# A change to a kernel

A Trainium2 kernel in raw Bass. Each change is traced through the code before it is run; then its result is given, and at the end why.

## The inputs

The reference program's inputs, by name, type and shape:

~~~text
x: float32 [64, 32, 512]
itok_B_0_15: int32 [64]
itok_B_6_15: int32 [64]
itok_Bx16_0_63: int32 [64, 16]
itok_B_207_1644: int32 [64]
L0_cond_weights: float32 [16, 32, 32]
L1_cond_base_weight: float32 [512, 512]
L1_cond_base_bias: float32 [512]
L1_cond_lora_A_w: float32 [32, 16, 512]
L1_cond_lora_B_w: float32 [32, 512, 16]
L2_cond_Wq: float32 [4096, 512]
L2_cond_Wk: float32 [1024, 512]
L2_cond_Wv: float32 [1024, 512]
L2_cond_Wo: float32 [512, 4096]
L2_cond_q_norm_w: float32 [128]
L2_cond_k_norm_w: float32 [128]
L2_cond_k_cache: float32 [64, 32, 8, 128]
L2_cond_v_cache: float32 [64, 32, 8, 128]
L3_cond_weights: float32 [16, 32, 32]
~~~

## The kernel

This version passes the check below. Parts that the changes do not touch are left out, as marked.

~~~python
from contextlib import ExitStack
import concourse.bass as bass
import numpy as np
from concourse import mybir
F32 = mybir.dt.float32
F32R = mybir.dt.float32r
I32 = mybir.dt.int32
ALU = mybir.AluOpType
ACT = mybir.ActivationFunctionType
B, C, T = 64, 32, 512
D, HQ, HK = 128, 32, 8
REP = HQ // HK
PAGES, PSIZE, NPP = 64, 32, 16
L = NPP * PSIZE
RANK, LORAS = 16, 32
CONDS = 16
P = 128
BT = P // C
# ... lines 19 to 25 stand in the diff
NU = B * HK
# ... lines 27 to 34 stand in the diff
TWO_PI = 2.0 * np.pi
C1 = 6.28125
C2 = float(np.float32(1.93500518798828125e-3))
# ... lines 38 to 40 left out
def ge(eng, sem, val):
    if not isinstance(val, int) or val > 0:
        eng.wait_ge(sem, val)
def build(nc, x, cond_row, id_row, bt_row, idx_pages, seq_tok, seq_all, w0, w3, wb, bias,
# ... lines 45 to 47 left out
    with ctx:
        def sb(name, shape, dt=F32):
            return ctx.enter_context(nc.sbuf_tensor(name, shape, dt))
        def rounded(name, region_at, offset, n):
            return nc.alloc_sbuf_tensor_at(name, [P, n], F32R, offset=region_at + 4 * offset)
# ... lines 53 to 70 stand in the diff
            at[0] += n
            assert at[0] <= 2 * KV
# ... lines 73 to 79 left out
        a4 = [inK(BT * HC * RANK).rearrange("p (c n) -> p c n", c=HC) for _ in range(4)]
        b4 = [inK(T) for _ in range(4)]
# ... lines 82 to 88 stand in the diff
        def inC(n):
            at[0] += n
            assert at[0] <= CSZ
            return regC[:, at[0] - n:at[0]]
        def parts(name, n):
            at[0] += n
            assert at[0] <= CSZ
            return rounded(name, atC, at[0] - n, n)[:, :]
# ... lines 97 to 104 left out
        st_sb = [inC(T) for _ in range(2)]
        sq_sb = inC(T)
        qn_sb = qr_sb[0].rearrange("p (k d) -> p k d", k=4)[:, 0:2, :]
        hmask = qr_sb[0][0:BT * RANK, 2 * P:3 * P]
# ... lines 109 to 120 stand in the diff
        ident = sb("ident", [P, P])
        iota = sb("iota", [P, L])
        rowc = sb("rowc", [P, 1])
        seqt = sb("seqt", [P, NT], I32)
        pos = sb("pos", [P, NT])
# ... lines 126 to 138 stand in the diff
        epsc = sb("epsc", [P, 1])
        nmx = sb("nmx", [P, 4])
        rs = sb("rs", [P, 4])
        rinv = sb("rinv", [P, 4])
        hold = sb("hold", [P, 4])
        S = [ctx.enter_context(nc.psum_tensor(f"S{i}", [P, 1024], F32)) for i in range(2)]
        bank4 = [ctx.enter_context(nc.psum_tensor(f"bank{i}", [P, 512], F32)) for i in range(4, 8)]
        bank = [S[0][:, 0:512], S[0][:, 512:1024], S[1][:, 0:512], S[1][:, 512:1024]] + [b[:, :] for b in bank4]
        pTA, pTB, oP, yP = bank[4:8]
        S0 = 512 - 9 * PSIZE
        scores = [S[i][:, S0:S0 + KW] for i in range(2)]
# ... lines 150 to 156 stand in the diff
        s_hmm, s_hT, s_mm1, s_x2 = sem("s_hmm"), sem("s_hT"), sem("s_mm1"), sem("s_x2")
# ... lines 158 to 164 stand in the diff
        s_vp, s_vc = sem("s_vp"), sem("s_vc")
        s_vst = [sem(f"s_vst{i}") for i in range(2)]
# ... lines 167 to 181 stand in the diff
        block = ctx.enter_context(nc.Block())
        @block.sync
        def _(sp):
            SP = [mybir.EngineType.SP]
            for dst, src in ((seqt[:], seq_tok), (invf, invf_c), (rowc[:], row_c), (qn_sb[:, 0, :], qn), (qn_sb[:, 1, :], kn)):
                sp.dma_start(dst, src).then_inc(s_rope_in, 16)
# ... lines 188 to 195 left out
            def load_tile(i, j):
                sp.dma_start(x_sb[j], x[bass.ds(i * 4 + j, 1)].rearrange("a p n -> p (a n)")).then_inc(s_xin[j], 16)
                _, rows = nc.values_load_multi_w_load_instructions(
# ... lines 199 to 210 left out
                    sp.wait_ge(s_mm1, i * 4 - 3 + j)
                    load_tile(i, j)
# ... lines 213 to 219 stand in the diff
            def load_pages(b, par):
                _, pages = nc.values_load_multi_w_load_instructions(
                    btab[0:1, bass.ds(b * NPP, NPP)], engines=SP, min_val=0, max_val=PAGES - 1)
                for n in range(NPP):
                    sp.dma_start(k_sb[par][:, n, :, :].rearrange("p h t -> p (h t)"),
                                 kT_cache[bass.ds(pages[n], 1)].rearrange("a p n -> p (a n)")).then_inc(s_k[par], 16)
            def load_own(b, par):
                sp.dma_start(k_sb[par][:, NPP, :, :].rearrange("p h t -> p (h t)"),
                             qkT_d[bass.ds(b, 1), :, HK:QKB, :].rearrange("a p e n -> p (a e n)")).then_inc(s_k[par], 16)
# ... lines 229 to 235 stand in the diff
            load_pages(0, 0)
            def store_qk(e, t):
                sp.wait_ge(s_qT, e * NT + t + 1)
                sp.dma_start(qkT_d[t * BT:(t + 1) * BT, :, bass.ds(e, 1), :].rearrange("b p a n -> p b (a n)"),
                             st_sb[t % 2].rearrange("p (b n) -> p b n", b=BT)).then_inc(s_qst[t % 2], 16)
            with sp.Fori(0, (QKB - 2) // 2) as ee:
                for k in range(2):
                    e = ee * 2 + k
                    for t in range(NT):
                        store_qk(e, t)
                        if t == NT - LAG:
                            sp.dma_start(w_raw[k],
                                         wqk[bass.ds(e + 2, 1)].rearrange("a p c n -> p (a c n)")).then_inc(s_w, 16)
            with sp.Fori(QKB - 2, QKB) as e:
                for t in range(NT):
                    store_qk(e, t)
            for j in range(2):
# ... lines 253 to 286 stand in the diff
            PL = [mybir.EngineType.Pool]
            pool.wait_ge(s_small, SMALL)
            pool.wait_ge(s_wts, 2 * WTS)
            def pick(i, j):
                ge(pool, s_hmm, i * 4 - 3 + j)
                _, rows = nc.values_load_multi_w_load_instructions(
                    ids[0:1, bass.ds(i * 16 + 4 * j, BT)], engines=PL, min_val=0, max_val=LORAS - 1)
                for b in range(BT):
                    nc.gpsimd.tensor_copy(a4[j][:, :, b * RANK:(b + 1) * RANK],
                                          la_sb[:, bass.ds(rows[b], 1), :].rearrange("p a (c r) -> p (a c) r", c=HC))\
                        .then_inc(s_pick[j], 1)
            for j in range(4):
                pick(0, j)
            with pool.Fori(1, NT // 4) as i:
                for j in range(4):
                    pick(i, j)
# ... lines 303 to 322 stand in the diff
                qv = qr_sb[t % 4].rearrange("p (h d) -> p h d", h=4)
                for lo, hi in ((0, HD), (HD, 0)):
                    nc.gpsimd.tensor_tensor(qv[:, :, lo:lo + HD], t1_sb[t % 2][:, :, lo:lo + HD],
                                            t2_sb[t % 2][:, :, hi:hi + HD], ALU.add).then_inc(s_qr, 1)
            for t in range(NT):
                add_halves(0, t)
            with pool.Fori(1, QKB) as e:
# ... lines 330 to 351 stand in the diff
                _, cs = nc.values_load_multi_w_load_instructions(
                    cond[0:1, bass.ds(tile * BT, BT)], engines=[mybir.EngineType.Activation], min_val=0, max_val=CONDS - 1)
                for b in range(BT):
                    at = slice(b * C, (b + 1) * C)
                    nc.scalar.copy(dst[at, at], table[at, bass.ds(cs[b], 1), :].rearrange("p a d -> p (a d)")).then_inc(done, 1)
            def tile1a(i, last):
                for j in range(4):
                    act.wait_ge(s_tx1, i * 4 + j + 1)
                    nc.scalar.copy(x1T_sb[j], bank[4 + j]).then_inc(s_x1T, 1)
                    if not last:
                        pick(bd0[j], w0_sb, i * 4 + (4 + j), s_pick0[j])
                for j in range(4):
                    act.wait_ge(s_tx2, i * 4 + j + 1)
                    nc.scalar.copy(x2T_hi[:, :, bass.ds((i * 4 + j) * P, P)],
                                   bank[4 + j].rearrange("p (c n) -> p c n", c=HC)).then_inc(s_x2T, 1)
# ... lines 367 to 373 stand in the diff
                if c == 0:
                    act.wait_ge(s_w, 16 * block + 16)
                at = slice(c * T, (c + 1) * T)
                nc.scalar.copy(w_hi[k][:, at], w_raw[k][:, at]).then_inc(s_whi, 1)
# ... lines 378 to 430 left out
            def split_k(n, u, pair):
                b, h = u // HK % 2, u % HK
# ... lines 433 to 462 stand in the diff
                exps(u, u)
# ... lines 464 to 469 stand in the diff
                for u in range(ROT):
# ... lines 471 to 477 stand in the diff
            def link(ins):
                chain[0] += 1
                ins.then_inc(s_dve, 1)
                dve.wait_ge(s_dve, chain[0])
            def tile1a(i):
                for j in range(4):
                    dve.wait_ge(s_mm0, i * 4 + j + 1)
                    nc.vector.tensor_tensor(x1_sb[j], bank[j], x_sb[j], ALU.add).then_inc(s_x1, 1)
# ... lines 486 to 494 left out
            def x2_low(i):
                for j in range(4):
                    at = bass.ds((i * 4 + j) * P, P)
                    dve.wait_ge(s_x2T, i * 4 + j + 1)
                    nc.vector.tensor_tensor(x2T_lo[:, :, at], bank[4 + j].rearrange("p (c n) -> p c n", c=HC),
                                            x2T_hi[:, :, at].bitcast(F32), ALU.subtract).then_inc(s_x2lo, 1)
            def split_w(block, k, c):
                dve.wait_ge(s_whi, block * HC + (c + 1))
                at = slice(c * T, (c + 1) * T)
                nc.vector.tensor_tensor(w_lo[k][:, at], w_raw[k][:, at], w_hi[k][:, at].bitcast(F32), ALU.subtract)\
                    .then_inc(s_wlo, 1)
# ... lines 506 to 512 stand in the diff
            for k in range(2):
                for c in range(HC):
# ... lines 515 to 534 left out
            for c in range(HC):
                split_w(VB, 0, c)
# ... lines 537 to 543 stand in the diff
                for half, sign in ((0, 1.0), (HD, -1.0)):
                    w = qn_sb[:, k, half:half + HD].unsqueeze(1).to_broadcast([P, NT, HD])
                    nc.vector.tensor_tensor(tabs[:, 2 * k, :, half:half + HD], cos3, w, ALU.mult)
                    last = nc.vector.scalar_tensor_tensor(out=tabs[:, 2 * k + 1, :, half:half + HD], in0=sin3, scalar=sign,
# ... lines 548 to 550 left out
            def rotate(e, t, k):
# ... lines 552 to 556 left out
                for m, dst in ((0, t1_sb), (1, t2_sb)):
                    for h in range(4):
                        last = nc.vector.scalar_tensor_tensor(
# ... lines 560 to 574 left out
            def make_mask(b, par):
                nc.vector.tensor_scalar(mask[par][:, 0:L], iota[:], seqf[:, bass.ds(b, 1)], NEG, ALU.is_ge, ALU.mult)\
                    .then_inc(s_mask, 1)
            def split_k(n, u):
# ... lines 579 to 587 stand in the diff
                    dve.wait_ge(s_mask, b + 1)
# ... lines 589 to 636 stand in the diff
                for u in range(ROT):
                    step(g + 1, u, g)
# ... lines 639 to 645 stand in the diff
                for c in range(4):
                    last = nc.tensor.transpose(dst[:, c * P:(c + 1) * P], src[:, c * P:(c + 1) * P], ident[:])
                return last
            def tile1a(i):
# ... lines 650 to 658 left out
                for j in range(4):
                    pe.wait_ge(s_x1T, i * 4 + j + 1)
                    pe.wait_ge(s_pick[j], i * 4 + 4)
                    for c in range(HC):
                        last = nc.tensor.matmul(bank[4 + j][0:BT * RANK, 0:P], a4[j][:, c, :],
# ... lines 664 to 710 left out
            pe.wait_ge(s_vc, VB * NT)
# ... lines 712 to 715 left out
                block_qk(ee * 2 + 1, 1, False)
                block_qk(ee * 2 + 2, 0, False)
# ... lines 718 to 723 stand in the diff
                    for at in halves:
# ... lines 725 to 778 stand in the diff
                for u in range(ROT, UG):
                    step(g, u, None)
                for u in range(ROT):
# ... lines 782 to 790 stand in the diff
    import concourse.bacc as bacc
# ... lines 792 to 798 left out
    arrays = {
# ... lines 800 to 806 left out
        "w0": np.tile(np.asarray(L0_cond_weights).transpose(1, 0, 2), (BT, 1, 1)),
        "w3": np.tile(np.asarray(L3_cond_weights).transpose(1, 0, 2), (BT, 1, 1)),
        "wb": np.asarray(L1_cond_base_weight).reshape(T, HC, P).transpose(2, 1, 0),
        "bias": np.asarray(L1_cond_base_bias).reshape(1, T),
        "lora_a": lora_a,
# ... lines 812 to 818 stand in the diff
        "v_cache": np.asarray(L2_cond_v_cache).reshape(PAGES * PSIZE, HK * D),
        "ident_c": np.eye(P, dtype=np.float32),
        "iota_c": np.tile(np.arange(L, dtype=np.float32), (P, 1)),
        "row_c": (np.arange(P) % C).astype(np.float32).reshape(P, 1),
        "invf_c": np.tile((1.0 / 10000.0 ** (np.arange(0, D, 2) / D)).astype(np.float32), (P, 1)),
# ... lines 824 to 832 left out
~~~

## The check

Each version is built for the chip and then run in the instruction-level simulator with its race detector on. The run must end, and the outputs must be finite and agree with the reference within bounds. A version can fail by a data race, a semaphore race, a deadlock, NaN or inf, wrong values, a read of memory that it has not written, or a refusal by the build. The simulator fills memory that was never written with NaN and refuses most reads of bytes that still belong to an earlier tile. The race detector takes semaphore waits and drains, with what follows from them, as order. Queue order serves between TensorE's matmuls and transposes, except in the row-tile case below; on another engine it does not order a compute instruction's write after an earlier compute instruction's read, whatever the distance. It also counts as data races, when nothing orders them, two engines on one PSUM bank and 32-partition quadrant, reads included; two matmuls from different row tiles of one tiling mode into one bank and quadrant; and two Pool instructions in which different Q7 cores both read or both write the same 16 partitions, the cores being counted from each operand's start partition. A wait on an engine's compute instruction covers its earlier compute instructions. Most reads of SBUF or PSUM bytes last written under another tensor's name are refused, padding included.

## Change 1, to the kernel above

~~~diff
--- before.py
+++ after.py
@@ -19,7 +19,6 @@
 NT = B // BT
 HC = T // P
 KW = (NPP + 1) * PSIZE
-PW = 5 * P
 QKB = HQ // 4 + HK // 4
 VB = HK // 4
 UG = BT * HK
@@ -27,8 +26,10 @@
 SPLIT_AT = 5
 SPLIT_LAG = 4
 LAG = 3
-ROT = 9
-WO_HEADS = [0, 5, 5, 5, 5, 5, 5, 2]
+ROT = 24
+H2 = HQ // 2
+WO_AT = {UG - 2: 0, UG - 1: 2, 0: 4, 1: 6, 2: 8, 3: 11, 4: 14, 5: H2}
+WO_SPLIT = 8
 SCALE = 1.0 / float(np.sqrt(D))
 EPS = 1e-6
 NEG = -1e30
@@ -53,18 +54,27 @@
         def sem(name):
             return ctx.enter_context(nc.semaphore(name))
         qkT_d = nc.dram_tensor("qkT_d", (B, D, QKB, P), F32, kind="Internal").ap()
-        v_d = nc.dram_tensor("v_d", (NT * P, HK * D), F32, kind="Internal").ap()
+        v_d = nc.dram_tensor("v_d", (REP, NT * P, VB, D), F32, kind="Internal").ap()
+        oT_d = nc.dram_tensor("oT_d", (NT, D, BT, T), F32, kind="Internal").ap()
         x2_d = nc.dram_tensor("x2_d", (NT, P, T), F32, kind="Internal").ap()
         atA = -(-nc.sbuf_base // 32) * 32
         regA = sb("regA", [P, HQ * T])
         x2T_hi, x2T_lo = (rounded(f"x2T_{part}", atA, i * HC * NT * P, HC * NT * P)[:, :].rearrange("p (c n) -> p c n", c=HC)
                           for i, part in enumerate(("hi", "lo")))
-        wo_sb = regA[:, :].rearrange("p (h n) -> p h n", h=HQ)
-        KSZ, VSZ = (NPP + 1) * HK * PSIZE, 5 * HK * D
-        KV = KSZ + VSZ
+        WSZ = H2 * T
+        wo_hi, wo_lo = (rounded(f"wo_{part}", atA, i * WSZ, WSZ)[:, :] for i, part in enumerate(("hi", "lo")))
+        wo_raw = regA[:, WSZ:2 * WSZ]
+        KSZ, VSZ, OSZ = (NPP + 1) * HK * PSIZE, 4 * HK * D, VB * D
+        KV = KSZ + VSZ + OSZ
+        atK = -(-nc.sbuf_base // 32) * 32
         regK = sb("regK", [P, 2 * KV])
         k_sb = [regK[:, i * KV:i * KV + KSZ].rearrange("p (s h t) -> p s h t", s=NPP + 1, h=HK) for i in range(2)]
-        v_sb = [regK[:, i * KV + KSZ:(i + 1) * KV].rearrange("p (k n) -> p k n", k=5) for i in range(2)]
+        v_sb = [regK[:, i * KV + KSZ:i * KV + KSZ + VSZ].rearrange("p (k n) -> p k n", k=4) for i in range(2)]
+        vo_sb = [regK[:, i * KV + KSZ + VSZ:(i + 1) * KV] for i in range(2)]
+        wo3_raw = regK[:, 0:WSZ]
+        wo3_lo = rounded("wo3_lo", atK, 0, WSZ)[:, :]
+        o3_raw = [regK[:, KV + i * H2 * P:KV + (i + 1) * H2 * P] for i in range(2)]
+        o3_parts = [rounded(f"o3_{part}", atK, KV + (2 + i) * H2 * P, H2 * P)[:, :] for i, part in enumerate(("hi", "lo"))]
         tabs = regK[:, KV:KV + 4 * NT * D].rearrange("p (k t d) -> p k t d", k=4, t=NT)
         at = [0]
         def inK(n):
@@ -82,7 +92,7 @@
         hT = [inK(P) for _ in range(4)]
         w0_sb = inK(CONDS * C).rearrange("p (k d) -> p k d", k=CONDS)
         la_sb = inK(LORAS * HC * RANK).rearrange("p (k n) -> p k n", k=LORAS)
-        CSZ = 27 * T
+        CSZ = 28 * T
         atC = -(-nc.sbuf_base // 32) * 32
         regC = sb("regC", [P, CSZ])
         at[0] = 0
@@ -109,12 +119,17 @@
         invf, seqi = qr_sb[0][:, 3 * P:3 * P + D // 2], qr_sb[0][:, 3 * P + D // 2:4 * P].bitcast(I32)
         idxi = qr_sb[1][:, 0:B * 4].bitcast(I32)
         at[0] = 0
-        oT = inC(HQ * P).rearrange("p (h n) -> p h n", h=HQ)
-        p_sb = [inC(PW) for _ in range(4)]
-        pT_sb = [inC(PW) for _ in range(2)]
+        oT_hi, oT_lo = (parts(f"oT_{part}", H2 * P) for part in ("hi", "lo"))
+        o3_hi, o3_lo = ((x, y) for x, y in zip((oT_hi, oT_lo), o3_parts))
+        p_sb = [inC(KW) for _ in range(4)]
+        po_sb = [inC(P) for _ in range(2)]
+        pT_sb = [inC(L) for _ in range(2)]
+        pTo_sb = inC(4 * P)
+        ones = inC(P)
+        o_st = inC(T)
         x2r = inC(T)
-        x3_sb = inC(T)
         q_sb = [inC(HK * P) for _ in range(2)]
+        xy = [o_st, x2r]
         k_hi, k_lo, q_hi, q_lo = ([parts(f"{name}{i}", n) for i in range(2)]
                                   for name, n in (("k_hi", KW), ("k_lo", KW), ("q_hi", P), ("q_lo", P)))
         mask = [sb(f"mask{i}", [P, KW]) for i in range(2)]
@@ -126,13 +141,13 @@
         seqf = sb("seqf", [P, B])
         HD = D // 2
         ang, turns, red = (regK[:, KV + (i + 4) * NT * HD:KV + (i + 5) * NT * HD] for i in range(3))
-        idx_all = sb("idx_all", [P, B * 4], I32)
+        idx_all = sb("idx_all", [P, (B + 1) * 4], I32)
         idx = [sb(f"idx{i}", [P, 4], I32) for i in range(4)]
         cond = sb("cond", [1, B], I32)
         ids = sb("ids", [1, B], I32)
         btab = sb("btab", [1, B * NPP], I32)
         w3_sb = sb("w3_sb", [P, CONDS, C])
-        bd3 = sb("bd3", [P, P])
+        bd3 = [pT_sb[i][:, 0:P] for i in range(2)]
         ss = sb("ss", [P, 4, 4])
         sd = sb("sd", [P, 4, 4])
         rstd = sb("rstd", [P, 4, 4])
@@ -150,7 +165,7 @@
         s_small, s_rope_in = sem("s_small"), sem("s_rope_in")
         s_wts = sem("s_wts")
         s_xin = [sem(f"s_xin{j}") for j in range(4)]
-        s_ones, s_zero = sem("s_ones"), sem("s_zero")
+        s_ones, s_zero, s_zero3 = sem("s_ones"), sem("s_zero"), sem("s_zero3")
         s_pick = [sem(f"s_pick{j}") for j in range(4)]
         s_pick0 = [sem(f"s_pick0{j}") for j in range(4)]
         s_mm0, s_x1, s_tx1, s_x1T = sem("s_mm0"), sem("s_x1"), sem("s_tx1"), sem("s_x1T")
@@ -158,7 +173,7 @@
         s_tx2, s_x2T = sem("s_tx2"), sem("s_x2T")
         s_x2st = [sem(f"s_x2st{j}") for j in range(4)]
         s_ang, s_sin, s_tab, s_dve = sem("s_ang"), sem("s_sin"), sem("s_tab"), sem("s_dve")
-        s_vz, s_pad, s_idx0 = sem("s_vz"), sem("s_pad"), sem("s_idx0")
+        s_idx0 = sem("s_idx0")
         s_w, s_whi, s_wlo = sem("s_w"), sem("s_whi"), sem("s_wlo")
         s_x2lo = sem("s_x2lo")
         s_khi, s_klo = sem("s_khi"), sem("s_klo")
@@ -167,15 +182,22 @@
         s_pj, s_ss, s_sd, s_rstd = sem("s_pj"), sem("s_ss"), sem("s_sd"), sem("s_rstd")
         s_rot, s_qr, s_tq, s_qT = sem("s_rot"), sem("s_qr"), sem("s_tq"), sem("s_qT")
         s_qst = [sem(f"s_qst{i}") for i in range(2)]
-        s_wo_in, s_idx = sem("s_wo_in"), sem("s_idx")
+        s_wo_in, s_wohi, s_wolo = sem("s_wo_in"), sem("s_wohi"), sem("s_wolo")
+        s_idx = sem("s_idx")
         s_k = [sem(f"s_k{i}") for i in range(2)]
         s_v = [sem(f"s_v{i}") for i in range(2)]
         s_vs = [sem(f"s_vs{i}") for i in range(2)]
-        s_mask, s_qk, s_mx, s_exp = sem("s_mask"), sem("s_qk"), sem("s_mx"), sem("s_exp")
-        s_ri, s_p, s_ta, s_tb = sem("s_ri"), sem("s_p"), sem("s_ta"), sem("s_tb")
-        s_evA, s_evB, s_pv, s_oev = sem("s_evA"), sem("s_evB"), sem("s_pv"), sem("s_oev")
-        s_wo, s_x3, s_bd3, s_l3 = sem("s_wo"), sem("s_x3"), sem("s_bd3"), sem("s_l3")
-        s_out, s_outst, s_x2r = sem("s_out"), sem("s_outst"), sem("s_x2r")
+        s_qhi, s_qp = sem("s_qhi"), sem("s_qp")
+        s_mask, s_qk, s_mx, s_exp, s_ri, s_p = (sem(f"s_{x}") for x in ("mask", "qk", "mx", "exp", "ri", "p"))
+        s_ta, s_tb, s_evA, s_evB = sem("s_ta"), sem("s_tb"), sem("s_evA"), sem("s_evB")
+        s_pv, s_po = sem("s_pv"), sem("s_po")
+        s_ohi, s_oev, s_ost, s_ostst = sem("s_ohi"), sem("s_oev"), sem("s_ost"), sem("s_ostst")
+        s_wo, s_x2r, s_x2y, s_x2yst = sem("s_wo"), sem("s_x2r"), sem("s_x2y"), sem("s_x2yst")
+        s_o3 = [sem(f"s_o3{i}") for i in range(2)]
+        s_xy = [sem(f"s_xy{i}") for i in range(2)]
+        s_o3hi, s_o3lo, s_wo3, s_x3 = sem("s_o3hi"), sem("s_o3lo"), sem("s_wo3"), sem("s_x3")
+        s_bd3 = [sem(f"s_bd3{i}") for i in range(2)]
+        s_l3, s_out, s_outst = sem("s_l3"), sem("s_out"), sem("s_outst")
         SMALL = 16 * 8
         WTS = 16 * 4
         KLOAD = 16 * (NPP + 2)
@@ -213,7 +235,8 @@
             for j in range(VB):
                 for t in range(NT):
                     sp.wait_ge(s_vc, j * NT + t + 1)
-                    sp.dma_start(v_d[t * P:(t + 1) * P, j * T:(j + 1) * T], st_sb[t % 2]).then_inc(s_vst[t % 2], 16)
+                    sp.dma_start(v_d[:, t * P:(t + 1) * P, j, :].rearrange("r p d -> p r d"),
+                                 st_sb[t % 2].rearrange("p (r d) -> p r d", r=REP)).then_inc(s_vst[t % 2], 16)
                 sp.wait_ge(s_vp, (j + 1) * NT)
                 sp.wait_ge(s_w, 16 * (2 + j))
                 sp.dma_start(w_raw[j], wqk[j].rearrange("p c n -> p (c n)")).then_inc(s_w, 16)
@@ -229,7 +252,9 @@
                 sp.dma_start(q_sb[par][:, :],
                              qkT_d[bass.ds(b, 1), :, 0:HK, :].rearrange("a p e n -> p (a e n)")).then_inc(s_k[par], 16)
             def load_own_v(b, par):
-                sp.dma_start(v_sb[par][0:C, 4, :], v_d[bass.ds(b * C, C), :]).then_inc(s_vs[par], 16)
+                for r in range(REP):
+                    sp.dma_start(vo_sb[par][r * C:(r + 1) * C, :],
+                                 v_d[r, bass.ds(b * C, C), :, :].rearrange("p j d -> p (j d)")).then_inc(s_vs[par], 16)
             sp.wait_ge(s_x2T, NT)
             for j in range(4):
                 sp.wait_ge(s_x2st[j], 16 * (NT // 4))
@@ -253,34 +278,63 @@
                 sp.wait_ge(s_qst[j], 16 * QKB * NT // 2)
                 sp.wait_ge(s_vst[j], 16 * VB * NT // 2)
             load_own(0, 0)
-            sp.wait_ge(s_vz, 1)
             load_own_v(0, 0)
             load_pages(1, 1)
             load_own(1, 1)
-            sp.wait_ge(s_vz, 2)
             load_own_v(1, 1)
-            for h in range(4):
-                sp.dma_start(wo_sb[:, h * 8:(h + 1) * 8, :], wo[:, h * 8:(h + 1) * 8, :]).then_inc(s_wo_in, 16)
+            sp.dma_start(wo_raw, wo[0]).then_inc(s_wo_in, 16)
             def group(g, first, last):
-                for k in range(2 if last else 4):
-                    b = g * 4 + (k + 2)
-                    par = k % 2
-                    sp.wait_ge(s_klo, g * UG + HK * (k + 1))
-                    load_pages(b, par)
-                    load_own(b, par)
-                    sp.wait_ge(s_pv, g * UG + HK * (k + 1))
-                    load_own_v(b, par)
-                    if k == 1 and not first:
-                        sp.wait_ge(s_out, g)
-                        sp.dma_start(out[bass.ds(g - 1, 1)].rearrange("a p n -> p (a n)"), x3_sb).then_inc(s_outst, 16)
-                ge(sp, s_outst, g * 16)
-                sp.dma_start(x2r, x2_d[bass.ds(g, 1)].rearrange("a p n -> p (a n)")).then_inc(s_x2r, 16)
+                for k in range(BT):
+                    b = g * BT + (k + 2)
+                    if not (last and k >= 2):
+                        sp.wait_ge(s_klo, g * UG + HK * (k + 1))
+                        load_pages(b, k % 2)
+                        sp.wait_ge(s_qp, g * UG + HK * (k + 1))
+                        load_own(b, k % 2)
+                        sp.wait_ge(s_po, g * (2 * BT) + 2 * (k + 1))
+                        load_own_v(b, k % 2)
+                    sp.wait_ge(s_ost, g * BT + (k + 1))
+                    sp.dma_start(oT_d[bass.ds(g, 1), :, k, :].rearrange("a p n -> p (a n)"), o_st).then_inc(s_ostst, 16)
+                    if last and k == 2:
+                        sp.wait_ge(s_klo, NU - HK)
+                        sp.wait_ge(s_po, NU // 4 - 2)
+                        sp.dma_start(wo3_raw, wo[1]).then_inc(s_wo_in, 16)
+                    if k == 0 and not first:
+                        sp.wait_ge(s_x2y, g)
+                        sp.dma_start(x2_d[bass.ds(g - 1, 1)].rearrange("a p n -> p (a n)"), x2r).then_inc(s_x2yst, 16)
+                    if k == 1:
+                        ge(sp, s_x2yst, g * 16)
+                        sp.dma_start(x2r, x2_d[bass.ds(g, 1)].rearrange("a p n -> p (a n)")).then_inc(s_x2r, 16)
             group(0, True, False)
             with sp.Fori(1, NT - 1) as g:
                 group(g, False, False)
             group(NT - 1, False, True)
-            sp.wait_ge(s_out, NT)
-            sp.dma_start(out[NT - 1], x3_sb).then_inc(s_outst, 16)
+            sp.wait_ge(s_klo, NU)
+            sp.wait_ge(s_po, NU // 4)
+            sp.wait_ge(s_ostst, 16 * B)
+            def load_o(g, i):
+                sp.dma_start(o3_raw[i], oT_d[bass.ds(g, 1)].rearrange("a p b n -> p (a b n)")).then_inc(s_o3[i], 16)
+            def load_xy(g, i):
+                sp.dma_start(xy[i], x2_d[bass.ds(g, 1)].rearrange("a p n -> p (a n)")).then_inc(s_xy[i], 16)
+            def store_out(g, i):
+                sp.wait_ge(s_out, g + 1)
+                sp.dma_start(out[bass.ds(g, 1)].rearrange("a p n -> p (a n)"), xy[i]).then_inc(s_outst, 16)
+            for i in range(2):
+                load_o(i, i)
+            sp.wait_ge(s_x2y, NT)
+            sp.dma_start(x2_d[NT - 1], x2r).then_inc(s_x2yst, 16)
+            sp.wait_ge(s_x2yst, 16 * NT)
+            for i in range(2):
+                load_xy(i, i)
+            with sp.Fori(0, NT // 2 - 1) as gg:
+                for i in range(2):
+                    sp.wait_ge(s_o3lo, gg * 2 + (i + 1))
+                    load_o(gg * 2 + (i + 2), i)
+                    store_out(gg * 2 + i, i)
+                    sp.wait_ge(s_outst, gg * 32 + (16 * i + 16))
+                    load_xy(gg * 2 + (i + 2), i)
+            for i in range(2):
+                store_out(NT - 2 + i, i)
             sp.wait_ge(s_outst, 16 * NT)
         @block.gpsimd
         def _(pool):
@@ -303,20 +357,19 @@
             pool.wait_ge(s_x2T, NT)
             for j in range(4):
                 pool.wait_ge(s_x2st[j], 16 * (NT // 4))
-            nc.gpsimd.memset(v_sb[0][:, 4, :], 0.0).then_inc(s_vz, 1)
             def next_idx(b, k):
                 nc.gpsimd.tensor_copy(idx[k][:], idx_all[:, bass.ds(b * 4, 4)]).then_inc(s_idx, 1)
-            def gather_v(k, par):
-                for m in range(4):
-                    nc.gpsimd.indirect_dma_start(
-                        out=v_sb[par][:, m, :], out_offset=None, in_=v_cache,
-                        in_offset=bass.IndirectOffsetOnAxis(ap=idx[k][:, m:m + 1], axis=0)).then_inc(s_v[par], 16)
+            def gather_v(k, par, m):
+                nc.gpsimd.indirect_dma_start(
+                    out=v_sb[par][:, m, :], out_offset=None, in_=v_cache,
+                    in_offset=bass.IndirectOffsetOnAxis(ap=idx[k][:, m:m + 1], axis=0)).then_inc(s_v[par], 16)
             pool.wait_ge(s_idx0, 1)
             next_idx(0, 0)
             next_idx(1, 1)
             next_idx(2, 2)
             pool.wait_ge(s_idx, 2)
-            gather_v(0, 0)
+            for m in range(4):
+                gather_v(0, 0, m)
             def add_halves(e, t):
                 pool.wait_ge(s_rot, e * NT + t + 1)
                 ge(pool, s_tq, e * NT + t - 3)
@@ -330,22 +383,47 @@
                 for t in range(NT):
                     add_halves(e, t)
             pool.wait_ge(s_tq, QKB * NT)
-            for i in range(4):
-                nc.gpsimd.memset(p_sb[i][:, KW:PW], 0.0).then_inc(s_pad, 1)
-            nc.gpsimd.memset(v_sb[1][:, 4, :], 0.0).then_inc(s_vz, 1)
-            gather_v(1, 1)
-            def group(g, last):
-                for k in range(2 if last else 4):
-                    b = g * 4 + (k + 2)
-                    pool.wait_ge(s_idx, b + 1)
-                    pool.wait_ge(s_pv, g * UG + HK * (k + 1))
-                    if not (last and k == 1):
+            nc.gpsimd.memset(ones, 1.0).then_inc(s_ones, 1)
+            nc.gpsimd.memset(pTo_sb, 0.0).then_inc(s_ones, 1)
+            pool.wait_ge(s_ones, 6)
+            for m in range(4):
+                gather_v(1, 1, m)
+            def split_q(n, u, pair):
+                b, h = u // HK % 2, u % HK
+                if h == 0:
+                    pool.wait_ge(s_k[b], pair * KLOAD + KLOAD)
+                ge(pool, s_qk, n - 1)
+                q = q_sb[b][:, h * P:(h + 1) * P]
+                nc.gpsimd.tensor_tensor(q_hi[u % 2], q, ones, ALU.mult).then_inc(s_qhi, 1)
+                pool.wait_ge(s_qhi, n + 1)
+                nc.gpsimd.tensor_tensor(q_lo[u % 2], q, q_hi[u % 2].bitcast(F32), ALU.subtract).then_inc(s_qp, 1)
+            def step(g, u):
+                n = g * UG + u
+                fixed = isinstance(n, int)
+                if not (fixed and n + 4 >= NU):
+                    split_q(n + 4, u + 4, g * 2 + (u + 4) // (2 * HK))
+                k, m = (u - 10) // HK, (u - 10) % HK
+                if m < 4 and not (fixed and not 2 <= g * BT + k + 2 < B):
+                    if m == 0:
+                        b = g * BT + (k + 2)
+                        pool.wait_ge(s_idx, b + 1)
+                        pool.wait_ge(s_po, g * (2 * BT) + 2 * (k + 1))
                         next_idx(b + 1, (k + 3) % 4)
-                    gather_v((k + 2) % 4, k % 2)
-            group(0, False)
-            with pool.Fori(1, NT - 1) as g:
-                group(g, False)
-            group(NT - 1, True)
+                    gather_v((k + 2) % 4, k % 2, m)
+            for u in range(4):
+                split_q(u, u, 0)
+            for u in range(ROT):
+                step(0, u)
+            with pool.Fori(0, NT - 1) as g:
+                for u in range(ROT, UG):
+                    step(g, u)
+                for u in range(ROT):
+                    step(g + 1, u)
+            for u in range(ROT, UG):
+                step(NT - 1, u)
+            pool.wait_ge(s_po, NU // 4)
+            for i in range(2):
+                nc.gpsimd.memset(bd3[i], 0.0).then_inc(s_zero3, 1)
         @block.scalar
         def _(act):
             def pick(dst, table, tile, done):
@@ -367,7 +445,7 @@
                     act.dma_start(x2_d[bass.ds(i * 4 + j, 1)].rearrange("a p n -> p (a n)"), x2_sb[j]).then_inc(s_x2st[j], 16)
             act.wait_ge(s_small, SMALL)
             act.wait_ge(s_wts, 2 * WTS)
-            act.wait_ge(s_zero, 5)
+            act.wait_ge(s_zero, 4)
             for j in range(4):
                 pick(bd0[j], w0_sb, j, s_pick0[j])
             def split_w(block, k, c):
@@ -433,30 +511,41 @@
                 if h == 0:
                     act.wait_ge(s_k[b], pair * KLOAD + KLOAD)
                 ge(act, s_qk, n - 1)
-                nc.scalar.copy(k_hi[u % 2].rearrange("p (s t) -> p s t", t=PSIZE), k_sb[b][:, :, h, :])
-                nc.scalar.copy(q_hi[u % 2], q_sb[b][:, h * P:(h + 1) * P]).then_inc(s_khi, 1)
+                nc.scalar.copy(k_hi[u % 2].rearrange("p (s t) -> p s t", t=PSIZE), k_sb[b][:, :, h, :]).then_inc(s_khi, 1)
             def exps(n, u):
                 act.wait_ge(s_mx, n + 1)
-                nc.scalar.activation(p_sb[u % 4][:, 0:KW], p_sb[u % 4][:, 0:KW], ACT.Exp, bias=nmx[:, u % 4:u % 4 + 1],
+                p = p_sb[u % 4]
+                nc.scalar.activation(p, p, ACT.Exp, bias=nmx[:, u % 4:u % 4 + 1],
                                      scale=-1.0, accum_out=rs[:, u % 4:u % 4 + 1]).then_inc(s_exp, 1)
-            def out_head(n, u):
-                act.wait_ge(s_pv, n + 1)
-                b, h = u // HK % BT, u % HK
-                nc.scalar.copy(oT[:, h * REP:(h + 1) * REP, b * C:(b + 1) * C],
-                               oP[:, 0:P].rearrange("p (r s) -> p r s", r=REP)).then_inc(s_oev, 1)
+            def out_heads(g, u):
+                q = (u - 5) // 4
+                act.wait_ge(s_po, g * HK + (q + 1))
+                if q % 2 == 0:
+                    if q == 0:
+                        ge(act, s_wo, g)
+                    b = q // 2
+                    nc.scalar.copy(oT_hi.rearrange("p (r n) -> p r n", n=P)[:, :, b * C:(b + 1) * C],
+                                   oP.rearrange("p (r s) -> p r s", s=C)).then_inc(s_ohi, 1)
+                else:
+                    ge(act, s_ostst, g * (16 * BT) + 16 * (q // 2))
+                    nc.scalar.copy(o_st, oP).then_inc(s_ost, 1)
+            def split_wo(half, h, raw):
+                if h == 0:
+                    act.wait_ge(s_wo_in, 16 * half + 16)
+                at = slice(h * T, (h + 1) * T)
+                nc.scalar.copy(wo_hi[:, at], raw[:, at]).then_inc(s_wohi, 1)
             def step(g, u):
                 n = g * UG + u
-                if not (isinstance(n, int) and n + 4 >= NU):
+                fixed = isinstance(n, int)
+                if not (fixed and n + 4 >= NU):
                     split_k(n + 4, u + 4, g * 2 + (u + 4) // (2 * HK))
                 act.wait_ge(s_ta, n + 1)
                 ge(act, s_pv, n - 1)
-                nc.scalar.copy(pT_sb[u % 2][:, 0:4 * P], pTA).then_inc(s_evA, 1)
-                if not (isinstance(n, int) and n + 2 >= NU):
+                nc.scalar.copy(pT_sb[u % 2], pTA).then_inc(s_evA, 1)
+                if not (fixed and n + 2 >= NU):
                     exps(n + 2, u + 2)
-                if not (isinstance(n, int) and n == 0):
-                    out_head(n - 1, (u - 1) % UG)
-                if u == ROT + 1:
-                    pick(bd3, w3_sb, g, s_bd3)
+                if u % 4 == 1 and not (fixed and n == 1):
+                    out_heads(g, u)
             for u in range(2):
                 split_k(u, u, 0)
             for u in range(2):
@@ -464,6 +553,8 @@
                 split_k(u + 2, u + 2, 0)
             for u in range(ROT):
                 step(0, u)
+                if 0 <= u - WO_SPLIT < H2:
+                    split_wo(0, u - WO_SPLIT, wo_raw)
             with act.Fori(0, NT - 1) as g:
                 for u in range(ROT, UG):
                     step(g, u)
@@ -471,7 +562,23 @@
                     step(g + 1, u)
             for u in range(ROT, UG):
                 step(NT - 1, u)
-            out_head(NU - 1, UG - 1)
+            out_heads(NT - 1, UG + 1)
+            def high(g, i):
+                act.wait_ge(s_o3[i], (g - i) * 8 + 16)
+                ge(act, s_wo3, g - 1)
+                nc.scalar.copy(o3_hi[i].rearrange("p (r b s) -> p b r s", b=BT, s=C),
+                               o3_raw[i].rearrange("p (b r s) -> p b r s", b=BT, s=C)).then_inc(s_o3hi, 1)
+                ge(act, s_l3, g - 1)
+                pick(bd3[i], w3_sb, g, s_bd3[i])
+            act.wait_ge(s_wo, NT)
+            act.wait_ge(s_zero3, 2)
+            high(0, 0)
+            for h in range(H2):
+                split_wo(1, h, wo3_raw)
+            high(1, 1)
+            with act.Fori(1, NT // 2) as gg:
+                for i in range(2):
+                    high(gg * 2 + i, i)
         @block.vector
         def _(dve):
             chain = [0]
@@ -506,7 +613,6 @@
             for j in range(4):
                 nc.vector.memset(bd0[j], 0.0).then_inc(s_zero, 1)
                 nc.vector.memset(hT[j][BT * RANK:BT * RANK + 1, :], 1.0).then_inc(s_ones, 1)
-            nc.vector.memset(bd3[:], 0.0).then_inc(s_zero, 1)
             dve.wait_ge(s_small, SMALL)
             tile1a(0)
             x2_low(0)
@@ -537,7 +643,8 @@
             for i in range(2):
                 nc.vector.memset(mask[i][:, L:KW], 0.0)
             nc.vector.tensor_copy(seqf[:], seqi)
-            nc.vector.tensor_scalar(idx_all[:], idxi, float(PSIZE), rowc[:], ALU.mult, ALU.add).then_inc(s_idx0, 1)
+            nc.vector.memset(idx_all[:, B * 4:], 0.0)
+            nc.vector.tensor_scalar(idx_all[:, 0:B * 4], idxi, float(PSIZE), rowc[:], ALU.mult, ALU.add).then_inc(s_idx0, 1)
             dve.wait_ge(s_sin, 2)
             sin3, cos3 = (trig[k].rearrange("p (t f) -> p t f", t=NT) for k in range(2))
             for k in range(2):
@@ -579,9 +686,7 @@
                 b, h = u // HK % 2, u % HK
                 dve.wait_ge(s_khi, n + 1)
                 nc.vector.tensor_tensor(k_lo[u % 2].rearrange("p (s t) -> p s t", t=PSIZE), k_sb[b][:, :, h, :],
-                                        k_hi[u % 2].rearrange("p (s t) -> p s t", t=PSIZE).bitcast(F32), ALU.subtract)
-                nc.vector.tensor_tensor(q_lo[u % 2], q_sb[b][:, h * P:(h + 1) * P], q_hi[u % 2].bitcast(F32),
-                                        ALU.subtract)\
+                                        k_hi[u % 2].rearrange("p (s t) -> p s t", t=PSIZE).bitcast(F32), ALU.subtract)\
                     .then_inc(s_klo, 1)
             def masked_max(n, u, b):
                 if u % HK == 0:
@@ -589,48 +694,67 @@
                 dve.wait_ge(s_qk, n + 1)
                 nc.vector.memset(hold[:, u % 4:u % 4 + 1], 0.0)
                 nc.vector.tensor_tensor_reduce(
-                    out=p_sb[u % 4][:, 0:KW], in0=scores[u % 2], in1=mask[u // HK % 2][:], scale=-SCALE, scalar=3e38,
+                    out=p_sb[u % 4], in0=scores[u % 2], in1=mask[u // HK % 2][:], scale=-SCALE, scalar=3e38,
                     op0=ALU.add, op1=ALU.min, accum_out=nmx[:, u % 4:u % 4 + 1]).then_inc(s_mx, 1)
-            def normalise(n, u):
+            def inverse(n, u):
                 dve.wait_ge(s_exp, n + 1)
                 nc.vector.reciprocal(rinv[:, u % 4:u % 4 + 1], rs[:, u % 4:u % 4 + 1]).then_inc(s_ri, 1)
+            def normalise(n, u):
                 dve.wait_ge(s_ri, n + 1)
-                nc.vector.tensor_scalar(p_sb[u % 4][:, 0:KW], p_sb[u % 4][:, 0:KW], rinv[:, u % 4:u % 4 + 1], None, ALU.mult)\
-                    .then_inc(s_p, 1)
+                p, j = p_sb[u % 4], u % 4
+                nc.vector.tensor_scalar(po_sb[u // 4 % 2][:, j * C:(j + 1) * C], p[:, L:KW], rinv[:, j:j + 1], None, ALU.mult)
+                nc.vector.tensor_scalar(p[:, 0:L], p[:, 0:L], rinv[:, j:j + 1], None, ALU.mult).then_inc(s_p, 1)
+            def out_low(g, b):
+                dve.wait_ge(s_ohi, g * BT + (b + 1))
+                at = slice(b * C, (b + 1) * C)
+                nc.vector.tensor_tensor(oT_lo.rearrange("p (r n) -> p r n", n=P)[:, :, at], oP.rearrange("p (r s) -> p r s", s=C),
+                                        oT_hi.rearrange("p (r n) -> p r n", n=P)[:, :, at].bitcast(F32), ALU.subtract)\
+                    .then_inc(s_oev, 1)
             def residual(g):
                 dve.wait_ge(s_wo, g + 1)
                 dve.wait_ge(s_x2r, g * 16 + 16)
-                nc.vector.tensor_tensor(x3_sb, yP, x2r, ALU.add).then_inc(s_x3, 1)
-            def finish(g):
-                dve.wait_ge(s_l3, g + 1)
-                nc.vector.tensor_tensor(x3_sb, yP, x3_sb, ALU.add).then_inc(s_out, 1)
+                nc.vector.tensor_tensor(x2r, yP, x2r, ALU.add).then_inc(s_x2y, 1)
+            def split_wo(half, h, lo, raw):
+                dve.wait_ge(s_wohi, half * H2 + h + 1)
+                at = slice(h * T, (h + 1) * T)
+                nc.vector.tensor_tensor(lo[:, at], raw[:, at], wo_hi[:, at].bitcast(F32), ALU.subtract).then_inc(s_wolo, 1)
             def step(g, u, before):
                 n = g * UG + u
-                last = isinstance(n, int)
-                if u % HK == 3 and not (last and n + HK >= NU):
+                fixed = isinstance(n, int)
+                if u % HK == 3 and not (fixed and n + HK >= NU):
                     make_mask(g * BT + (u // HK + 1), (u // HK + 1) % 2)
-                if not (last and n + 2 >= NU):
+                if not (fixed and n + 1 >= NU):
+                    inverse(n + 1, u + 1)
+                if not (fixed and n + 2 >= NU):
                     masked_max(n + 2, u + 2, g * BT + (u + 2) // HK)
-                dve.wait_ge(s_tb, n + 1)
-                ge(dve, s_pv, n - 1)
-                nc.vector.tensor_copy(pT_sb[u % 2][:, 4 * P:PW], pTB[:, 0:P]).then_inc(s_evB, 1)
-                if not (last and n + 1 >= NU):
+                if u % 4 == 3:
+                    dve.wait_ge(s_tb, g * HK + (u // 4 + 1))
+                    ge(dve, s_po, g * HK + u // 4)
+                    for r in range(4):
+                        rows = slice(r * C, (r + 1) * C)
+                        last = nc.vector.tensor_copy(pTo_sb[rows, r * P:(r + 1) * P], pTB[rows, 0:P])
+                    last.then_inc(s_evB, 1)
+                if not (fixed and n + 1 >= NU):
                     normalise(n + 1, u + 1)
-                if not (last and n + 4 >= NU):
+                if not (fixed and n + 4 >= NU):
                     split_k(n + 4, u + 4)
-                if before is not None and u == ROT - 2:
+                if u % HK == 5:
+                    out_low(g, u // HK)
+                if before is not None and u == 6:
                     residual(before)
-                if before is not None and u == ROT - 1:
-                    finish(before)
+            dve.wait_ge(s_ones, 6)
             make_mask(0, 0)
             for u in range(2):
                 split_k(u, u)
             for u in range(2):
                 masked_max(u, u, 0)
                 split_k(u + 2, u + 2)
+            inverse(0, 0)
             normalise(0, 0)
             for u in range(ROT):
                 step(0, u, None)
+                if 0 <= u - WO_SPLIT < H2:
+                    split_wo(0, u - WO_SPLIT, wo_lo, wo_raw)
             with dve.Fori(0, NT - 1) as g:
                 for u in range(ROT, UG):
                     step(g, u, None)
@@ -639,7 +763,32 @@
             for u in range(ROT, UG):
                 step(NT - 1, u, None)
             residual(NT - 1)
-            finish(NT - 1)
+            def low(g, i):
+                dve.wait_ge(s_o3hi, g + 1)
+                nc.vector.tensor_tensor(o3_lo[i].rearrange("p (r b s) -> p b r s", b=BT, s=C),
+                                        o3_raw[i].rearrange("p (b r s) -> p b r s", b=BT, s=C),
+                                        o3_hi[i].rearrange("p (r b s) -> p b r s", b=BT, s=C).bitcast(F32), ALU.subtract)\
+                    .then_inc(s_o3lo, 1)
+            def residual3(g, i):
+                dve.wait_ge(s_wo3, g + 1)
+                dve.wait_ge(s_xy[i], (g - i) * 8 + 16)
+                nc.vector.tensor_tensor(xy[i], bank[i], xy[i], ALU.add).then_inc(s_x3, 1)
+            def finish(g, i):
+                dve.wait_ge(s_l3, g + 1)
+                nc.vector.tensor_tensor(xy[i], bank[2 + i], xy[i], ALU.add).then_inc(s_out, 1)
+            low(0, 0)
+            for h in range(H2):
+                split_wo(1, h, wo3_lo, wo3_raw)
+            low(1, 1)
+            residual3(0, 0)
+            with dve.Fori(0, NT // 2 - 1) as gg:
+                for i in range(2):
+                    low(gg * 2 + (i + 2), i)
+                    residual3(gg * 2 + (i + 1), 1 - i)
+                    finish(gg * 2 + i, i)
+            residual3(NT - 1, 1)
+            for i in range(2):
+                finish(NT - 2 + i, i)
         @block.tensor
         def _(pe):
             def transposes(dst, src):
@@ -718,6 +867,7 @@
             block_qk(QKB - 1, 1, True)
             def score(n, u):
                 pe.wait_ge(s_klo, n + 1)
+                pe.wait_ge(s_qp, n + 1)
                 ge(pe, s_mx, n - 1)
                 halves = (slice(0, 9 * PSIZE), slice(9 * PSIZE, KW))
                 for m, (q, k) in enumerate(((q_hi, k_hi), (q_hi, k_lo), (q_lo, k_hi))):
@@ -725,54 +875,63 @@
                         last = nc.tensor.matmul(scores[u % 2][:, at], q[u % 2], k[u % 2][:, at],
                                                 start=(m == 0), stop=(m == 2))
                 last.then_inc(s_qk, 1)
-            def turn_p(n, u):
+            def turn_p(g, u):
+                n = g * UG + u
                 pe.wait_ge(s_p, n + 1)
                 ge(pe, s_evA, n)
                 transposes(pTA, p_sb[u % 4]).then_inc(s_ta, 1)
-                ge(pe, s_evB, n)
-                nc.tensor.transpose(pTB[:, 0:P], p_sb[u % 4][:, 4 * P:PW], ident[:]).then_inc(s_tb, 1)
-            def values(n, u, pair):
-                b, h = u // HK % 2, u % HK
-                if h == 0:
+                if u % 4 == 3:
+                    ge(pe, s_evB, g * HK + u // 4)
+                    nc.tensor.transpose(pTB[:, 0:P], po_sb[u // 4 % 2], ident[:]).then_inc(s_tb, 1)
+            def values(g, u):
+                n = g * UG + u
+                b, j = u // HK % 2, u % 4
+                if u % HK == 0:
+                    pair = g * 2 + u // (2 * HK)
                     pe.wait_ge(s_v[b], pair * 64 + 64)
-                    pe.wait_ge(s_vs[b], pair * 16 + 16)
+                    ge(pe, s_ost, g * BT + u // HK)
+                elif j == 0:
+                    pe.wait_ge(s_oev, g * BT + (u // HK + 1))
                 pe.wait_ge(s_evA, n + 1)
-                pe.wait_ge(s_evB, n + 1)
-                ge(pe, s_oev, n)
-                for m in range(5):
-                    last = nc.tensor.matmul(oP[:, 0:P], v_sb[b][:, m, h * D:(h + 1) * D], pT_sb[u % 2][:, m * P:(m + 1) * P],
-                                            start=(m == 0), stop=(m == 4))
+                for m in range(4):
+                    last = nc.tensor.matmul(oP[:, j * P:(j + 1) * P], v_sb[b][:, m, u % HK * D:(u % HK + 1) * D],
+                                            pT_sb[u % 2][:, m * P:(m + 1) * P],
+                                            start=(j == 0 and m == 0), stop=False)
                 last.then_inc(s_pv, 1)
+                if j == 3:
+                    if u % HK == 3:
+                        pe.wait_ge(s_vs[b], (g * 2 + u // (2 * HK)) * 64 + 64)
+                    pe.wait_ge(s_evB, g * HK + (u // 4 + 1))
+                    at = u // 4 % 2 * D
+                    nc.tensor.matmul(oP, vo_sb[b][:, at:at + D], pTo_sb, start=False, stop=True).then_inc(s_po, 1)
+            def split_product(dst, o, w, h, first, last):
+                rows, cols = slice(h * P, (h + 1) * P), slice(h * T, (h + 1) * T)
+                for m, (a, c) in enumerate(((0, 0), (0, 1), (1, 0))):
+                    done = nc.tensor.matmul(dst, o[a][:, rows], w[c][:, cols], start=(first and m == 0), stop=(last and m == 2))
+                return done
             def out_proj(g, h0, h1):
                 if h0 == 0:
-                    pe.wait_ge(s_oev, g * UG + UG)
-                    pe.wait_ge(s_wo_in, 64)
+                    pe.wait_ge(s_oev, g * BT + BT)
+                    pe.wait_ge(s_wolo, H2)
                 for h in range(h0, h1):
-                    last = nc.tensor.matmul(yP, oT[:, h, :], wo_sb[:, h, :], start=(h == 0), stop=(h == HQ - 1))
-                if h1 == HQ:
+                    last = split_product(yP, (oT_hi, oT_lo), (wo_hi, wo_lo), h, h == 0, h == H2 - 1)
+                if h1 == H2:
                     last.then_inc(s_wo, 1)
-            def mix3(g):
-                pe.wait_ge(s_x3, g + 1)
-                pe.wait_ge(s_bd3, g * BT + BT)
-                nc.tensor.matmul(yP, bd3[:], x3_sb, start=True, stop=True).then_inc(s_l3, 1)
             def step(g, u, before):
                 n = g * UG + u
                 fixed = isinstance(n, int)
                 if not (fixed and n + 2 >= NU):
                     score(n + 2, u + 2)
-                turn_p(n, u)
-                if before is not None and u < len(WO_HEADS):
-                    h0 = sum(WO_HEADS[:u])
-                    if WO_HEADS[u]:
-                        out_proj(before, h0, h0 + WO_HEADS[u])
-                if before is not None and u == ROT - 1:
-                    mix3(before)
-                if not (fixed and n == 0):
-                    m = (u - 1) % UG
-                    values(n - 1, m, g * 2 + m // (2 * HK) if u else g * 2 - 1)
+                turn_p(g, u)
+                of = g if u >= UG - 2 else before
+                if u in WO_AT and WO_AT[u] < H2 and of is not None:
+                    out_proj(of, WO_AT[u], WO_AT[(u + 1) % UG])
+                if u > 0:
+                    values(g, u - 1)
+                elif not (fixed and n == 0):
+                    values(g - 1, UG - 1)
             score(0, 0)
             score(1, 1)
-            pe.wait_ge(s_pad, 4)
             for u in range(ROT):
                 step(0, u, None)
             with pe.Fori(0, NT - 1) as g:
@@ -782,9 +941,28 @@
                     step(g + 1, u, g)
             for u in range(ROT, UG):
                 step(NT - 1, u, None)
-            values(NU - 1, UG - 1, 2 * NT - 1)
-            out_proj(NT - 1, 0, HQ)
-            mix3(NT - 1)
+            values(NT - 1, UG - 1)
+            out_proj(NT - 1, WO_AT[0], H2)
+            def out_proj3(g, i, first):
+                pe.wait_ge(s_o3lo, g + 1)
+                ge(pe, s_x3, g - 1)
+                for h in range(H2):
+                    if first:
+                        pe.wait_ge(s_wolo, H2 + h + 1)
+                    last = split_product(bank[i], (o3_hi[i], o3_lo[i]), (wo_hi, wo3_lo), h, h == 0, h == H2 - 1)
+                last.then_inc(s_wo3, 1)
+            def mix3(g, i):
+                pe.wait_ge(s_x3, g + 1)
+                pe.wait_ge(s_bd3[i], (g - i) * 2 + BT)
+                nc.tensor.matmul(bank[2 + i], bd3[i], xy[i], start=True, stop=True).then_inc(s_l3, 1)
+            out_proj3(0, 0, True)
+            out_proj3(1, 1, False)
+            mix3(0, 0)
+            with pe.Fori(1, NT // 2) as gg:
+                for i in range(2):
+                    out_proj3(gg * 2 + i, i, False)
+                    mix3(gg * 2 + (i - 1), 1 - i)
+            mix3(NT - 1, 1)
 def kernel(x, itok_B_0_15, itok_B_6_15, itok_Bx16_0_63, itok_B_207_1644, L0_cond_weights, L1_cond_base_weight,
            L1_cond_base_bias, L1_cond_lora_A_w, L1_cond_lora_B_w, L2_cond_Wq, L2_cond_Wk, L2_cond_Wv, L2_cond_Wo,
            L2_cond_q_norm_w, L2_cond_k_norm_w, L2_cond_k_cache, L2_cond_v_cache, L3_cond_weights):
@@ -812,7 +990,7 @@
         "lora_b": np.asarray(L1_cond_lora_B_w).transpose(0, 2, 1),
         "wqk": np.concatenate([blocks(L2_cond_Wq, HK), blocks(L2_cond_Wk, HK // 4)]),
         "wv": blocks(L2_cond_Wv, VB),
-        "wo": np.asarray(L2_cond_Wo).reshape(T, HQ, D).transpose(2, 1, 0),
+        "wo": np.asarray(L2_cond_Wo).reshape(T, 2, H2, D).transpose(1, 3, 2, 0).reshape(2, D, H2 * T),
         "qn": np.repeat(np.asarray(L2_cond_q_norm_w).reshape(1, D), P, axis=0),
         "kn": np.repeat(np.asarray(L2_cond_k_norm_w).reshape(1, D), P, axis=0),
         "kT_cache": np.asarray(L2_cond_k_cache).transpose(0, 3, 2, 1).reshape(PAGES, D, HK * PSIZE),
~~~

### Trace

1. The diff, hunk by hunk.
- Constants: `PW` goes, `ROT` 9→24, `H2`=16, `WO_AT`, `WO_SPLIT`=8. NT=16, UG=32, NU=512, KW=544, L=512.
- DRAM: `v_d` reshaped, `oT_d` added. `regA` now carries `wo_hi`, `wo_lo`, `wo_raw`. `regK` gets `vo_sb`, `wo3_raw`, `wo3_lo`, `o3_raw`, `o3_parts`.
- `CSZ` 27T→28T. `regC` is laid out anew: `oT_hi/lo`, `p_sb`, `po_sb`, `pT_sb`, `pTo_sb`, `ones`, `o_st`, `x2r`.
- `idx_all` widened; `bd3` aliases `pT_sb`; new semaphores.
- Sync: V stores and loads, `group` rewritten, a tail phase.
- Pool: `split_q`, gathers spread over steps, `bd3` memsets.
- Scalar: `out_heads`, `split_wo`, `high`.
- Vector: `inverse`, `out_low`, `residual`, the tail.
- Tensor: `values` fills all of `oP`, split `out_proj`, `out_proj3`, `mix3`.
- Host: `wo` in two halves.

2. Space. KV was 4352+5120=9472 and is now 4352+4096+256=8704, so `regK` shrinks by 6 KiB per partition while `regC` grows by 2 KiB. The new `regC` layout is 4096+2176+256+1024+512+128+512+512+2048+2688=13952 ≤ 14336. `wo3_raw` 8192 ≤ KV. The `o3` parts end at 8704+8192=16896 ≤ 17408. Lines 73 to 79, which feed `assert at[0] <= 2 * KV`, are left out.

3. Names. `wo_raw` (written as `regA`) overlays `wo_lo`. Scalar reads slice h, vector then reads it after `s_wohi` and overwrites it as `wo_lo`; the PE reads `wo_lo` after `s_wolo`≥16. Each slice is read under the name that last wrote it. The `wo[0]` load follows the `s_qst` waits, which follow the projections that read `x2T`.

4. Does the sync loop deadlock? For group g, k=0 sync waits `s_po` 8g+2 and `s_ost` 4g+1, then `s_x2y`≥g, given by `residual` at vector step 6. Scalar `out_heads` at u=17 waits `s_ostst` 64g+16, issued at k=0 before that wait. Keys of batch 2 are needed by `split_k` at step 12; they wait only on `s_klo` 32g+8 (step 3). Values of batch 2 are gathered at pool steps 10 to 13, after `s_po` 8g+2 (PE step 8), and first needed at PE step 17. At g=0, u=2, k=-1 gives batch 1, excluded by `2 <=`. No cycle appears here.

5. Is `s_ostst` a semaphore race? Store k+1 follows `s_ost`, whose copy waited for store k, so one store is in flight. `s_outst`: the last two `store_out` DMAs are awaited only at 256, their full sum. `s_wo_in`: the second load is issued 15 groups after the wait at 16.

6. `oP` (bank 6). `out_heads` at u=5: q=0, waits `s_po` 8g+1, copies to `oT_hi`; `out_low` follows `s_ohi`; `values` u=4 waits `s_oev` 4g+1. At u=9, q=1 copies to `o_st`; `values` u=8 waits `s_ost` 4g+1. At u=1 of group g+1, q=-1: `s_po` 8(g+1), `s_ostst` 64(g+1)-16, which match q=7 of group g. The engines alternate on the bank. One `start` clears the bank, the other column groups overwrite, and the own-V matmul accumulates, as the Trainium skill's PSUM page describes for groups on disjoint columns.

7. `out_proj` timing. `WO_AT` gives heads 0-2 at u=30, 2-4 at u=31, then up to 16 at u=4. `s_oev` 4g+4 comes at vector step 29 after `s_po` 8g+7 (PE step 28). Scalar overwrites `oT_hi` at u=5 only after `s_wo`≥g. `yP` restarts at u=30, after `s_oev` from vector step 29, which covers `residual` at step 6.

8. `pTo_sb`/`pTB`. Copies wait `s_tb` and `s_po` 8g+u//4; the next transpose waits `s_evB`. The off-diagonal zeros are behind `dve.wait_ge(s_ones, 6)`: four from the `hT` memsets plus two pool memsets. `po_sb[0]` is rewritten by `normalise(8)` at vector step 7, after the `s_tb` 2 wait there.

9. Index tiles. `next_idx(b+1, (k+3)%4)` at k=0 writes `idx[3]`, at k=1 `idx[0]`, read by batch 0 gathers; `s_po`≥4 follows the PE's `s_v[0]` wait. At b=63, `next_idx(64)` reads the memset column block, covered by the later `s_idx0` increment. Waits at `s_idx` b+1 match the count of copies.

10. Tail overlays. `wo3_raw` covers `k_sb[0]` and most of `v_sb[0]`; batch 62 is done at `s_klo` 504 and `s_po` 126. `o3_raw` lies over `k_sb[1]`, behind `s_klo` 512. `bd3` memsets follow `s_po` 128, after the last `pT_sb` reads. `wo_hi` is rewritten after `s_wo`≥16. `xy[0]`=`o_st` is loaded after `s_ostst` 1024, and `x2r` after `s_x2yst` 256.

11. Tail banks 0 to 3 alias `scores`; the last `masked_max` precedes `low(0)` on vector, which `s_o3lo` covers. `out_proj3(g)` waits `s_x3` g-1, freeing `bank[i]`. Does `mix3(g)` overwrite `bank[2+i]` while `finish(g-2)` reads? Vector order: low2, res1, fin0, low3, res2; `mix3(2)` waits `s_x3` 3 from res2, which covers fin0. `low(g)` rewriting `o3_lo[i]` follows `s_o3hi`, whose copy waited `s_wo3` g-1. `load_o(g+2)` waits `s_o3lo` g+1.

12. Tail deadlock? Vector low2 needs high2, which needs `s_o3[0]` 32 (after `s_o3lo` 1) and `s_wo3` 1. Its pick needs `s_l3` 1, from mix3(0), which needs `s_x3` 1 and `s_bd3[0]` 4, both available. PE: proj2 needs low2, mix3(1) needs res1, next on vector. res2 needs `load_xy(2)`, after the store of tile 0, after fin0. Sync waits `s_o3lo` 2 before `load_o(3)`, already met. The chain advances.

13. Same-engine neighbours. `split_q`: `q_hi[u%2]` rewritten after `s_qk` n-1; score(n-2) waited `s_qp` n-1, so the earlier pool read is covered. `inverse(n+1)` overwrites `rinv[j]`, read by `normalise(n-3)`: `s_exp` n+2 follows scalar step n-2's wait `s_ta` n-1, after `s_p` n-1. `masked_max(n+2)` rewrites the slot of n-2: score(n+2) follows turn_p(n-1)'s predecessor on the PE queue, which covers the transposes, and turn_p waited `s_p`. `load_own_v` writes 32-partition blocks by DMA only.

14. Values. `v_d[r,p,j]` holds head 4j+r; `pTo_sb` row block r pairs with head 4·half+r, and `at` picks the half. `oT` columns are (j, rep, s), giving head index 16·half+4j+rep, matching `wo`'s (half, h). The `stop=False` flags leave one `stop=True` per group.

15. Legality. Pool now writes a float32r operand in SBUF; whether the builder accepts this the Trainium skill does not say. `ones` and `pTo_sb` overlay earlier `regC` tiles, written after `s_tq` 160; their earlier users are in lines 97 to 104, left out. The vector copies start at partitions 0, 32, 64, 96.

16. No printed line shows a fault. The riskiest new access is `mix3` writing `bank[2 + i]` against `finish`, closed by `pe.wait_ge(s_x3, g + 1)`. Residual risk lies in the pool float32r write and the pool memsets over reused `regC` bytes. The forecast is a pass.

Verdict before the run: it passes the check (chance of passing: 62 in 100).

### Result

The version passed the check.

## Why change 1 passed

A near version failed with a data race:

~~~text
PsumBankConflict: PSUM bank conflict (core 0): PE WRITE(bank6) and the earlier PE WRITE(bank6) both use PSUM bank 6, partitions 0-31, and nothing orders them: the earlier instruction is PE instruction #3312 and engine PE is only synchronized with PE instructions through #3293. PSUM collision: two Tensor Engine matmuls from different row tiles (stationary operands at SBUF partitions 0 and 32, tiling mode 32x128) write the same PSUM bank quadrant (partitions 0-127 and 0-127) without ordering. The PE array runs different row tiles of one tiling mode concurrently; on trn2 this is NRT error 1004 (PSUM_COLLISION) at 4 or more fp32 columns per matmul and silently wrong sums at 1-2 columns.
[cut]
~~~

From that version to this one (the hunks that bear on the fault; one other is left out):

~~~diff
--- before.py
+++ after.py
@@ -125,5 +125,5 @@
         po_sb = [inC(P) for _ in range(2)]
         pT_sb = [inC(L) for _ in range(2)]
-        pTo_sb = inC(P)
+        pTo_sb = inC(4 * P)
         ones = inC(P)
         o_st = inC(T)
@@ -385,5 +385,6 @@
             pool.wait_ge(s_tq, QKB * NT)
             nc.gpsimd.memset(ones, 1.0).then_inc(s_ones, 1)
-            pool.wait_ge(s_ones, 5)
+            nc.gpsimd.memset(pTo_sb, 0.0).then_inc(s_ones, 1)
+            pool.wait_ge(s_ones, 6)
             for m in range(4):
                 gather_v(1, 1, m)
@@ -730,5 +731,8 @@
                     dve.wait_ge(s_tb, g * HK + (u // 4 + 1))
                     ge(dve, s_po, g * HK + u // 4)
-                    nc.vector.tensor_copy(pTo_sb, pTB[:, 0:P]).then_inc(s_evB, 1)
+                    for r in range(4):
+                        rows = slice(r * C, (r + 1) * C)
+                        last = nc.vector.tensor_copy(pTo_sb[rows, r * P:(r + 1) * P], pTB[rows, 0:P])
+                    last.then_inc(s_evB, 1)
                 if not (fixed and n + 1 >= NU):
                     normalise(n + 1, u + 1)
@@ -739,4 +743,5 @@
                 if before is not None and u == 6:
                     residual(before)
+            dve.wait_ge(s_ones, 6)
             make_mask(0, 0)
             for u in range(2):
@@ -899,9 +904,5 @@
                     pe.wait_ge(s_evB, g * HK + (u // 4 + 1))
                     at = u // 4 % 2 * D
-                    for r in range(4):
-                        rows = slice(r * C, (r + 1) * C)
-                        last = nc.tensor.matmul(oP[:, r * P:(r + 1) * P], vo_sb[b][rows, at:at + D], pTo_sb[rows, :],
-                                                start=False, stop=(r == 3))
-                    last.then_inc(s_po, 1)
+                    nc.tensor.matmul(oP, vo_sb[b][:, at:at + D], pTo_sb, start=False, stop=True).then_inc(s_po, 1)
             def split_product(dst, o, w, h, first, last):
                 rows, cols = slice(h * P, (h + 1) * P), slice(h * T, (h + 1) * T)
~~~

The most fragile place is the product with the batch's own values, written into `oP`, which is `bank6` by `pTA, pTB, oP, yP = bank[4:8]`. The near version issued four matmuls, `vo_sb[b][rows, at:at + D]` against `pTo_sb[rows, :]`, each on 32 partitions. The message names stationary operands at partitions 0 and 32 in mode 32x128, likely r=0 and r=1, both writing partitions 0-127 of bank 6.

The rule comes from the message and from the Trainium skill's page "PSUM — Partial Sum Buffer", which agree: different row tiles of one tiling mode must not write one bank and quadrant unordered, and disjoint columns do not help. The check takes queue order between matmuls as order except across row tiles of one tiling mode that write one bank and quadrant. Each matmul wrote 128 columns, above the four at which error 1004 is reported.

The passing version issues one 128-partition matmul, `nc.tensor.matmul(oP, vo_sb[b][:, at:at + D], pTo_sb, start=False, stop=True)`, so no second row tile exists. Heads stay apart because `pTo_sb` is block-diagonal: vector copies only `pTo_sb[rows, r * P:(r + 1) * P]`, and the rest keeps the zeros of `nc.gpsimd.memset(pTo_sb, 0.0)`. `dve.wait_ge(s_ones, 6)`, four `hT` memsets plus two pool memsets, orders that memset before the first copy. The simulator pass settles nothing about the chip: not run.

The trace in hindsight. No step tested row tiles on bank 6, the risk the near run exposes. Steps 6 and 8 came nearest, with the accumulating own-V matmul and the zeros behind `s_ones` 6; step 16 ranked `mix3` riskiest instead.

Step 4 is false in "they wait only on `s_klo` 32g+8": `split_k` waits `s_k` for `KLOAD`, 18 DMAs, and two of them, in `load_own`, also wait `s_qp` 32g+8. No cycle follows.

Steps 2 and 15 left open lines not printed. The pass settles, for the build and simulator, the `regK` assert, the pool float32r write and the pool memsets over reused `regC` bytes.

To carry over. When a change adds matmuls whose operands are 32-partition slices, check whether two of them start at different partitions and write the same PSUM bank and quadrant with no wait between them. Where one full-height matmul replaces them through a block-diagonal operand, check that its zeros are written and ordered before the first block copy.
